# A change to a kernel

A Trainium2 kernel in raw Bass for eight cores. Each change is traced through the code before it is run; then its result is given, and at the end why.

## The inputs

The reference program's inputs, by name, type and shape, before any split over the cores:

~~~text
L0_attn_hidden_states: float32 [4, 512, 512]
L0_attn_Wq: float32 [512, 512]
L0_attn_Wkv: float32 [512, 32]
L0_attn_Wo: float32 [512, 512]
L0_ffn_route_w: float32 [8, 512]
L0_ffn_A: float32 [8, 16, 512]
L0_ffn_Bw: float32 [8, 512, 16]
L1_attn_w_qkv: float32 [1536, 512]
L1_attn_b_qkv: float32 [1536]
L1_attn_w_out: float32 [512, 512]
L1_attn_b_out: float32 [512]
L1_ffn_W_base: float32 [512, 512]
L1_ffn_b_base: float32 [512]
L1_ffn_lora_A: float32 [16, 8, 512]
L1_ffn_lora_B: float32 [16, 512, 8]
L1_ffn_router_W: float32 [16, 512]
L1_ffn_router_b: float32 [16]
L1_ffn_domain_prior: float32 [16]
L1_ffn_active: int32 [4]
~~~

## The kernel

This version passes the check below. Parts that the changes do not touch are left out, as marked.

~~~python
from contextlib import ExitStack
import numpy as np
import concourse.bass as bass
from concourse import mybir
F32 = mybir.dt.float32
F32R = mybir.dt.float32r
BF16 = mybir.dt.bfloat16
I32 = mybir.dt.int32
ALU = mybir.AluOpType
ACT = mybir.ActivationFunctionType
AX = mybir.AxisListType
CORES = 8
P = 128
BATCH, SEQ, D = 4, 512, 512
SHARERS = CORES // BATCH
KC = D // P
QT = SEQ // P
OWN = P // SHARERS
OWN_SEQ = SEQ // SHARERS
OT = OWN_SEQ // P
HEADS, HD = 32, 16
# ... lines 22 to 26 left out
SCORE_SCALE = HD ** -0.5
RSQRT_MAGIC = 1597463007.0
SIGN_BIT = -2.0 ** 31
UH = 4
# ... lines 31 to 40 stand in the diff
GATED = E0 * R0 + E0
PICKED = Z1 + A1
GROUPS = [(0, 1), (2, 3)]
OWN_GROUPS = [(0,), (1,)]
OTHERS = {"s": "select", "p": "pick", "c": "cut", "k": "project", "n": "rest"}
# ... lines 46 to 52 left out
def merged(steps, groups, order):
    at = {g: iter(steps) for g in "AB"}
    for g in order:
        if g in at:
            yield next(at[g]), groups["AB".index(g)]
# ... lines 58 to 61 left out
class Attention:
    def __init__(self, tag, own_k, width, groups, half, pieces, done_with, first, views=None):
        self.first = first
        self.tag, self.own_k, self.width, self.half = tag, own_k, width, half
        self.queries = width * QT
        self.rows = self.queries // P
        self.groups = groups
        self.pieces = pieces
# ... lines 70 to 78 left out
        self.at = {item: i for i, item in enumerate(order)}
# ... lines 80 to 83 left out
ATT0 = Attention(
# ... lines 85 to 87 left out
ATT1 = Attention(
# ... lines 89 to 92 left out
def macaron(nc, w, out):
    ctx = ExitStack()
    def sb(name, shape, dt=F32, c=ctx):
        return c.enter_context(nc.sbuf_tensor(name, shape, dt))
    def ps(name, shape, dt=F32):
        return ctx.enter_context(nc.psum_tensor(name, shape, dt))
    def sem(name):
        return ctx.enter_context(nc.semaphore(name))
    def sems(tag, names):
        return {n: sem(tag + n) for n in names.split()}
    def split(name, shape, c=ctx):
        return sb(name + "_high", shape, F32R, c), sb(name + "_low", shape, F32R, c)
    def dram(name, shape, dt=F32):
        return nc.dram_tensor(name, shape, dt, kind="Internal").ap()
    with ctx:
        x = sb("x", [P, QT, D])
        act_high, act_low = split("act", [P, KC, SEQ])
# ... lines 110 to 120 left out
        b_qk1 = sb("b_qk1", [P, 2 * CHUNKS])
        b_o1 = sb("b_o1", [P, D])
        b_v1 = sb("b_v1", [P, CHUNKS])
        sums = sb("sums", [P, 2, SEQ // HD])
        neg_max = sb("neg_max", [P, QT, UH])
# ... lines 126 to 132 stand in the diff
        number8 = sb("number8", [P, E0])
        mx, pick = sb("mx", [P, QT]), sb("pick", [P, QT])
        hit, gate = sb("hit", [P, QT, E0]), sb("gate", [P, QT, E0])
        lg, ex, al = (sb(n, [P, QT, A1]) for n in ("lg", "ex", "al"))
        nm, sm, rs = (sb(n, [P, QT]) for n in ("nm", "sm", "rs"))
        wz = sb("wz", [P, QT, Z1])
        def shared(first, then):
            made = []
            sizes = [sum((2 if t == BF16 else 4) * int(np.prod(s[1:])) for _, s, t in each) for each in (first, then)]
            with ExitStack() as c:
                made.append([sb(n, s, t, c) for n, s, t in first])
            with ExitStack() as c:
                made.append([sb(n, s, t, c) for n, s, t in then])
            sb(first[0][0] + "_place", [P, max(sizes) // 4])
            return made
        def pair(name, shape):
            return [(name + "_high", shape, F32R), (name + "_low", shape, F32R)]
# ... lines 150 to 163 stand in the diff
        w_v1, w_k1 = kv1[0:2], kv1[2:4]
        half_w = [P, KC, D // 2]
        first, then = shared(
            pair("w_q0", full) + pair("w_kv0", [P, KC, KV_COLS])
            + [("Qs0", [USED, STACKS, UH, SEQ], BF16)] + pair("w_o0", full)
            + [("staged", half_w, F32)] + pair("cut", half_w),
            pair("w_base", full) + [("gap", [P, D + P], F32)]
            + [("Qs1", [USED, STACKS, UH, OWN_SEQ], BF16), ("Ks1", [USED, STACKS, UH, SEQ], BF16)] + pair("w_q1", full))
        w_q0, w_kv0, Qs0, w_o0, staged, cut = first[0:2], first[2:4], first[4], first[5:7], first[7], first[8:10]
        w_base, Qs1, Ks1, w_q1 = then[0:2], then[3], then[4], then[5:7]
# ... lines 174 to 180 left out
        (lora_a, lora_b), (o_raw,) = shared([("lora_a", [P, D], F32), ("lora_b", [P, D], F32)], [("o_raw", [P, 2, SEQ], F32)])
        (rout,), (wzT,) = shared([("rout", [E1, D], F32)], [("wzT", [Z1 + 1, QT, P], F32)])
        rb, prior, lprior = sb("rb", [E1, 1]), sb("prior", [E1, 1]), sb("lprior", [E1, 1])
        bias_bc, ones16 = sb("bias_bc", [E1, P]), sb("ones16", [E1, P])
        Y = [ps(f"Y{t}", [P, 512]) for t in range(QT)]
# ... lines 186 to 194 stand in the diff
        got_raw0 = [sem("got_" + n) for n in ("wkv0", "wq0", "wo0")]
        got_ar0, got_b0, got_key_rows, got_slope, got_pos, got_rows, got_raw1, got_bias = (
            sem(n) for n in ("got_ar0", "got_b0", "got_key_rows", "got_slope", "got_pos", "got_rows", "got_raw1", "got_bias"))
        iotas, made_masks, zeroed, key_cut, slope_cut, slope_wide, keys_in = (
            sem(n) for n in ("iotas", "made_masks", "zeroed", "key_cut", "slope_cut", "slope_wide", "keys_in"))
        high0, low0, masks, s_pick, prior_log, picked, pick_read, pick_low = (
            sem(n) for n in ("high0", "low0", "masks", "s_pick", "prior_log", "picked", "pick_read", "pick_low"))
        got_staged, split1, cut_stored = sem("got_staged"), sem("split1"), sem("cut_stored")
        cut_in = {n: sem(n + "_in") for n in cut_dram}
        keys1_in, ones_in, own_in, stored = (
            sem(n) for n in ("keys1_in", "ones_in", "own_in", "stored"))
        ln_names = "s_ln xhat xt_ready xt_high "
        F = {"a_": sems("ab_", ln_names + "up_done s_gate wh_done wt_ready wt_done y_ready x_done"),
             "c_": sems("cd_", ln_names + "xt_low z_ready s_gate s_mix lg_done ex_done wz_done wt_ready wt_done y_ready x_done"),
             "p_": sems("pq_", ln_names + "xt_low v_ready v_done")}
        F.update({"b_": F["a_"], "d_": F["c_"], "q_": F["p_"]})
        def nth(tag, t):
# ... lines 212 to 221 stand in the diff
        HEAD0 = [("Q", 0), ("K", 0)] + [("Q", c) for c in range(1, CHUNKS)]
        HEAD1 = [(kind, c) for c in range(CHUNKS) for kind in "KQ"]
        BANKS0 = [Z[0], Z[3], Z[1], Z[2], Y[3]]
        BANKS1 = [Z[0], Z[2], Z[1], Z[3], Y[3]]
        START = steps_of("a_", FFN0) + steps_of("p_", ("ln", "T"))
        MIDDLE = [("m_", "out")] + steps_of("b_", FFN0) + steps_of("c_", FFN1) + steps_of("q_", ("ln", "T", "V"))
        LAST = [("h_", "out")] + steps_of("d_", FFN1)
# ... lines 229 to 231 left out
        def tile_of(t):
            return slice(t * P, (t + 1) * P)
        def x_of(tag):
            return x_own if tag == "d_" else x
        def head_items(at):
# ... lines 237 to 247 stand in the diff
            if not at.own_k:
                return buf[:, 0:len(members), :]
            each = at.views[kt]
            if len(members) == each:
                return buf[:, 0, 0:each * wide].rearrange("p (j w) -> p j w", w=wide)
            return buf[:, :, 0:each * wide].rearrange("p i (j w) -> p i j w", w=wide)
        def probs_of(at, kt, members):
            if not at.own_k:
                return probs[kt % 2][:, (members[0] - kt) * UH * P:(members[-1] + 1 - kt) * UH * P].rearrange("p (b w) -> p b w", w=UH * P)
            wide = at.queries - kt * at.width
            view = probs[kt % 2][:, 0:UH * wide].rearrange("p (j w) -> p j w", w=wide)
            each = at.views[kt]
            return view if each == len(members) else view.rearrange("p (i j) w -> p i j w", j=each)
        def probs_for(at, kt, j):
            wide = at.queries - kt * at.width
            if at.own_k:
                return probs[kt % 2][:, j * wide:(j + 1) * wide]
            return probs[kt % 2][:, 0:UH * wide].rearrange("p (b j w) -> p b j w", j=UH, w=P)[:, :, j, :]
        def item_read(eng, at, item):
            s = AT[at.tag]
            if item[0] == "M":
                eng.wait_ge(s["rows_out"], item[1] + 1)
# ... lines 270 to 286 stand in the diff
            return Ks1[0:rows, n % STACKS, j, cols] if at.own_k else k_all[0:rows, cols]
        with nc.Block() as block:
            @block.tensor
            def _(pe):
                def products(dst, factors, start=True, stop=True):
                    for i, (a, b) in enumerate(factors):
                        last = pe.matmul(dst, a, b, start=start and i == 0, stop=stop and i == len(factors) - 1)
# ... lines 294 to 302 left out
                def keep_busy(count):
                    for _ in range(count):
                        pe.matmul(Z[3].rearrange("p (k q) -> p k q", q=P), identb[:],
                                  identb[:].unsqueeze(1).broadcast_to([P, 512 // P, P]), start=True, stop=True)
# ... lines 307 to 360 left out
                def output(at, t, chunks):
                    s, weights = AT[at.tag], w_o1 if at.own_k else w_o0
                    pe.wait_ge(s["norm_done"], chunks[-1] + 1 + (t if chunks[-1] == CHUNKS - 1 else 0))
                    if chunks[0] == 0:
                        if t == QT - 1:
                            pe.wait_ge(s["o_done"], UNITS)
                        if t == 0:
                            for item in at.items[-TURNS:]:
                                item_read(pe, at, item)
                            if at.own_k:
# ... lines 371 to 374 left out
                    last = products(Y[t][:], thrice(act_cols(tile_of(t)), lambda k: (weights[0][:, k, :], weights[1][:, k, :]), chunks),
                                    start=chunks[0] == 0, stop=chunks[-1] == CHUNKS - 1)
                    if chunks[-1] == CHUNKS - 1:
                        last.then_inc(s["out_done"], 1)
                run = {"T": turn_rows, "up": up, "down": down, "z": low_rank, "base": base, "experts": experts, "V": values_of_tile}
                def step(tag, name, tiles):
                    for t in tiles:
                        if name == "turn":
                            (turn_gated if tag in ("a_", "b_") else turn_mixed)(tag, t)
                        elif name == "out":
                            output(ATT0 if tag == "m_" else ATT1, t, range(CHUNKS - 1, CHUNKS))
                        elif name in run:
                            run[name](tag, t)
                def project(at, i, kind, c, tokens=slice(0, SEQ)):
                    s = AT[at.tag]
                    cols = slice(c * P, (c + 1) * P)
                    if not at.own_k:
                        weights = w_kv0 if kind == "K" else w_q0
                        cols = slice(0, KV_COLS) if kind == "K" else cols
                    else:
                        weights = w_k1 if kind == "K" else w_q1
                    if at.own_k and kind == "Q":
                        moving = lambda k: tuple(a[:, k, :].rearrange("p (t q) -> p t q", q=P)[:, :, 0:OWN] for a in (act_high, act_low))
                        tokens = slice(0, at.queries)
                    else:
# ... lines 400 to 405 stand in the diff
                        last.then_inc(s["proj"], 1)
                def max_scores(at, n, lo, hi):
                    s = AT[at.tag]
                    for g in range(lo, hi):
# ... lines 410 to 414 left out
                        qt, heads = at.groups[g]
                        wide, mask = at.keys(g), causal_own if at.own_k else causal
                        masked = SHARERS * P if at.own_k else P
                        view = turning[at.at[item] % 3][:, 0:len(heads) * wide].rearrange("p (h k) -> p h k", k=wide)
                        for i, j in enumerate(heads):
                            pe.matmul(view[:, i, :], queries(at, n)[0:MAX0, j, tile_of(qt)],
                                      keys(at, n, j, MAX0, slice(0, wide)), start=i == 0, stop=False)
                        pe.matmul(view[:, :, wide - masked:wide], identb[:],
                                  mask[:].unsqueeze(1).broadcast_to([P, len(heads), masked]),
                                  start=False, stop=True).then_inc(s["ready"], 1)
                def max_rows(at, n):
                    s, item = AT[at.tag], ("M", n)
                    pe.wait_ge(s["max_split"], n + 1)
                    item_read(pe, at, at.items[at.at[item] - 3])
                    rows = PARTS * UH * at.rows
                    pe.matmul(turning[at.at[item] % TURNS][0:rows, 0:P], nm_parts[:, 0:rows], identb[:], start=True, stop=True
                              ).then_inc(s["ready"], 1)
                def scores(at, n, i):
                    s, NP = AT[at.tag], len(at.pieces)
                    kt, members = at.pieces[i]
                    if i == 0:
                        pe.wait_ge(s["max_in"], (n + 1) * 16)
                    if n * NP + i >= 2:
                        pe.wait_ge(s["exp_done"], n * NP + i - 1)
                    if at.own_k:
                        each, wide = at.views[kt], at.queries - kt * at.width
# ... lines 441 to 456 left out
                    last.then_inc(s["s_ready"], 1)
                def values(at, n, kt):
                    s, NP = AT[at.tag], len(at.pieces)
                    pe.wait_ge(s["exp_done"], n * NP + at.done_with[kt])
                    if kt == 0 and n > 0:
                        pe.wait_ge(s["o_done"], n)
# ... lines 463 to 466 left out
                    last.then_inc(s["pv_done"], 1)
                def gather(at, n):
                    s, r = AT[at.tag], (n % 2) * UH * HD
                    pe.wait_ge(s["o_done"], n + 1)
# ... lines 471 to 474 left out
                def units(at):
                    G, NP, s = len(at.groups), len(at.pieces), AT[at.tag]
                    mid = (at.half + G + 1) // 2
# ... lines 478 to 480 left out
                    pe.wait_ge(AT[at.tag]["lo_done"], len(head_items(at)))
# ... lines 482 to 518 left out
                    pe.wait_ge(s["exp_done"], UNITS * NP)
# ... lines 520 to 534 left out
                def project_group(tiles):
# ... lines 536 to 539 left out
                    order = range(ATT0.first)
                    if tiles == GROUPS[0]:
                        order = sorted(order, key=lambda i: HEAD0[i][0] != "K")
                    for i in order:
                        kind, c = HEAD0[i]
                        pe.wait_ge(high0, 1 if kind == "K" else 2)
                        pe.wait_ge(low0, 1 if kind == "K" else 2)
                        project(ATT0, i, kind, c, slice(tiles[0] * P, (tiles[-1] + 1) * P))
# ... lines 548 to 555 left out
                s = AT["m_"]
                for i in range(ATT0.first, len(HEAD0)):
                    project(ATT0, i, *HEAD0[i])
                pe.wait_ge(s["rest_done"], HEAD0.index(("K", 0)) + 1)
                pe.wait_ge(s["v_in"], 1)
                for t in range(QT):
# ... lines 562 to 568 stand in the diff
                pe.wait_ge(s["v_read"], 1)
                units(ATT0)
                first_half = slice(0, len(GROUPS[0]) * P)
                for (tag, name), tiles in merged(MIDDLE, GROUPS, MIDDLE_ORDER):
                    step(tag, name, tiles)
                    if tag == "project":
# ... lines 575 to 577 left out
                        for i in EARLY_KEYS:
                            project(ATT1, i, *HEAD1[i], first_half)
                s = AT["h_"]
                pe.wait_ge(split1, SPLIT_AT["w_k1"])
                pe.wait_ge(cut_in["w_q1"], 32)
                for i, (kind, c) in enumerate(HEAD1):
                    if i == QT:
                        pe.wait_ge(F["q_"]["v_done"], QT)
# ... lines 586 to 591 stand in the diff
                for (tag, name), tiles in merged(LAST, OWN_GROUPS, LAST_ORDER):
                    step(tag, name, tiles)
            @block.scalar
            def _(act):
                def take_rows(tag, t):
                    s = F[tag]
                    act.wait_ge(s["xt_ready"], nth(tag, t))
                    act.copy((xT if tag in ("a_", "b_") else act_high)[:, :, tile_of(t)],
                             Y[t][:].rearrange("p (k q) -> p k q", k=KC)).then_inc(s["xt_high"], 1)
                def take_turned(tag, t):
                    s = F[tag]
                    act.wait_ge(s["wt_ready"], nth(tag, t))
                    if tag in ("a_", "b_"):
                        act.copy(whT[:, t, :], Y[t][:, 0:P]).then_inc(s["wt_done"], 1)
                    else:
                        act.copy(wzT[0:Z1, t, :], Z[t][0:Z1, 0:P]).then_inc(s["wt_done"], 1)
                def take_values(tag, t):
                    s = F[tag]
                    act.wait_ge(s["v_ready"], t + 1)
                    act.copy(vv1[:, t, :, :, 0], Y[t][:].rearrange("p (h d) -> p h d", h=HEADS)).then_inc(s["v_done"], 1)
                def exp_logits(tag, t):
                    s = F[tag]
                    act.wait_ge(s["lg_done"], nth(tag, t))
                    act.activation(ex[:, t, :], lg[:, t, :], ACT.Exp, bias=nm[:, t:t + 1],
                                   accum_out=sm[:, t:t + 1]).then_inc(s["ex_done"], 1)
                run = {"V": take_values, "T": take_rows, "turn": take_turned, "z": exp_logits}
                def step(tag, name, tiles):
                    for t in tiles:
# ... lines 620 to 644 stand in the diff
                        act.wait_ge(s["max_in"], n * 16)
                    act.wait_ge(s["ready"], at.at[("M", n)] + 1)
                    rows = PARTS * UH * at.rows
                    act.copy(nm_rows[0:rows, :], turning[at.at[("M", n)] % TURNS][0:rows, 0:P]).then_inc(s["rows_out"], 1)
                def exps(at, n, i):
                    s, NP = AT[at.tag], len(at.pieces)
                    kt, members = at.pieces[i]
                    if n * QT + kt >= 2:
                        act.wait_ge(s["pv_done"], n * QT + kt - 1)
                    act.wait_ge(s["s_ready"], n * NP + i + 1)
                    act.activation(probs_of(at, kt, members), scores_view(at, i), ACT.Exp, scale=SCORE_SCALE).then_inc(s["exp_done"], 1)
                def units(at):
                    s, NP = AT[at.tag], len(at.pieces)
                    copy_max(at, 0)
                    for n in range(UNITS):
                        for i in range(NP - 2):
                            exps(at, n, i)
                        if n + 1 < UNITS:
                            copy_max(at, n + 1)
                        exps(at, n, NP - 2)
                        exps(at, n, NP - 1)
                        if n >= 2:
                            act.wait_ge(s["packed"][n % 2], (n // 2) * 32)
                        act.wait_ge(s["pv_done"], (n + 1) * QT)
# ... lines 669 to 675 stand in the diff
                    if tag == "cut":
                        for i, (m, (h, _)) in enumerate(((kv0, w_kv0), (q0, w_q0))):
                            act.wait_ge(got_raw0[i], 16)
                            act.copy(h[:], m[:]).then_inc(high0, 1)
# ... lines 680 to 682 left out
                    if tag == "pick":
                        act.wait_ge(picked, 1)
                        act.copy(w_z1[0][:].rearrange("p k m -> p (k m)"), Z[0][:, 0:KC * PICKED]).then_inc(pick_read, 1)
                        act.wait_ge(picked, 2)
                        act.copy(w_b1[0:Z1, :], Z[1][0:Z1, :]).then_inc(pick_read, 1)
                        act.wait_ge(picked, 3)
                        act.copy(gate_b[:], Z[2][:, 0:A1]).then_inc(pick_read, 1)
                for i, (kind, c) in enumerate(HEAD0):
                    high(ATT0, i, kind, c)
                units(ATT0)
# ... lines 693 to 695 left out
                for i, (kind, c) in enumerate(HEAD1):
                    high(ATT1, i, kind, c)
                units(ATT1)
# ... lines 699 to 701 left out
            def _(dve):
                V_SCALE = (1024.0 / 27.0) ** 2
                LN = 9
                def norm(tag, tiles):
# ... lines 706 to 712 left out
                    def statistics(t, v, y, a):
                        if tag == "a_":
                            dve.wait_ge(got_x[t], 16)
                        elif tag in ("b_", "d_"):
                            dve.wait_ge(AT["m_" if tag == "b_" else "h_"]["x_done"], t + 1)
# ... lines 718 to 774 left out
                def mix(tag, tiles):
# ... lines 776 to 780 left out
                    for j, t in enumerate(tiles):
                        dve.wait_ge(s["s_mix"], base + j + 1)
                        dve.tensor_scalar(al[:, t, :], ex[:, t, :], rs[:, t:t + 1], 2.0, ALU.mult, ALU.mult).then_inc(s["s_mix"], 1)
                    for j, t in enumerate(tiles):
                        dve.wait_ge(s["s_mix"], base + G + j + 1)
                        dve.tensor_tensor(wz[:, t, :].rearrange("p (a r) -> p a r", a=A1),
                                          Z[t][:, 0:Z1].rearrange("p (a r) -> p a r", a=A1),
                                          al[:, t, :].unsqueeze(2).broadcast_to([P, A1, R1]), ALU.mult).then_inc(s["wz_done"], 1)
                def add_output(tag, tiles):
                    s = AT[tag]
                    for t in tiles:
                        xt = (x_own if tag == "h_" else x)[:, t, :]
                        dve.wait_ge(s["out_done"], t + 1)
                        if tag == "h_":
                            dve.wait_ge(s["s_bias"], t + 1)
                        dve.tensor_tensor(xt, Y[t][:], xt, ALU.add).then_inc(s["x_done"], 1)
                run = {"ln": norm, "T": low_rows, "up": route, "down": add_half, "z": logits, "base": mix,
# ... lines 798 to 814 stand in the diff
                    else:
                        dve.tensor_tensor(left, src, h, ALU.subtract).then_inc(s["rest_done"], 1)
                    dve.wait_ge(s["rest_done"], i + 1)
                    dve.wait_ge(s["mid_done"], i + 1)
                    dve.tensor_tensor(l, left, m, ALU.subtract).then_inc(s["lo_done"], 1)
                def maxima(at, n, lo, hi):
                    s = AT[at.tag]
                    for g in range(lo, hi):
                        item = ("A", n, g)
                        dve.wait_ge(s["ready"], at.at[item] + 1)
                        if g == 0 and n > 0:
                            dve.wait_ge(s["max_split"], n)
                        qt, heads = at.groups[g]
                        m, wide = len(heads), at.keys(g)
                        dve.tensor_reduce(neg_max[:, qt, heads[0]:heads[0] + m],
                                          turning[at.at[item] % 3][:, 0:m * wide].rearrange("p (h k) -> p h k", h=m),
                                          AX.X, ALU.max, negate=True).then_inc(s["bank_read"], 1)
                def split_max(at, n):
                    s = AT[at.tag]
                    parts = nm_parts[:, 0:PARTS * UH * at.rows].rearrange("p (i h t) -> p i t h", i=PARTS, h=UH)
                    found, left = neg_max[:, 0:at.rows, :], nm_rest[:, 0:at.rows, :]
                    item_read(dve, at, ("A", n, len(at.groups) - 1))
                    if n > 0:
                        dve.wait_ge(s["ready"], at.at[("M", n - 1)] + 1)
                    dve.tensor_copy(parts[:, 0], found).then_inc(s["s_split"], 1)
                    dve.wait_ge(s["s_split"], 3 * n + 1)
                    dve.tensor_tensor(left, found, parts[:, 0], ALU.subtract).then_inc(s["s_split"], 1)
                    dve.wait_ge(s["s_split"], 3 * n + 2)
                    dve.tensor_copy(parts[:, 1], left).then_inc(s["s_split"], 1)
                    dve.wait_ge(s["s_split"], 3 * n + 3)
                    dve.tensor_tensor(parts[:, 2], left, parts[:, 1], ALU.subtract).then_inc(s["max_split"], 1)
# ... lines 846 to 854 left out
                def normalise(at, c, src, cols, inverses, k):
                    s, o = AT[at.tag], oT[:, c % 2, cols]
                    h, l = act_high[:, c, cols], act_low[:, c, cols]
                    dve.tensor_tensor(o, src, den[:, inverses, cols], ALU.mult).then_inc(s["s_norm"], 1)
# ... lines 859 to 936 left out
                dve.tensor_copy(slope_parts[:, 0:1], slope_rest[:]).then_inc(slope_cut, 1)
                dve.wait_ge(slope_cut, 2)
                dve.tensor_tensor(slope_rest[:], slope_rest[:], slope_parts[:, 0:1], ALU.subtract).then_inc(slope_cut, 1)
                dve.wait_ge(slope_cut, 3)
                dve.tensor_copy(slope_parts[:, 1:2], slope_rest[:]).then_inc(slope_cut, 1)
                dve.wait_ge(slope_cut, 4)
                dve.tensor_tensor(slope_parts[:, 2:3], slope_rest[:], slope_parts[:, 1:2], ALU.subtract).then_inc(slope_cut, 1)
# ... lines 944 to 961 left out
                for i in range(ATT0.first):
                    if i == 2:
                        dve.wait_ge(s["v_ready"], 1)
                        dve.tensor_copy(vv0[:, :, :, 0], Z[3][:, 0:QT * HD].rearrange("p (t d) -> p t d", t=QT)).then_inc(s["v_read"], 1)
# ... lines 966 to 979 left out
            def _(pool):
# ... lines 981 to 985 left out
                def split_half(i):
# ... lines 987 to 994 left out
                    if name == "w_base":
                        pool.wait_ge(AT["m_"]["proj"], len(HEAD0))
# ... lines 997 to 1016 left out
                pool.memset(vv0[:, :, :, 1], 1.0).then_inc(ones_in, 1)
                pool.wait_ge(got_key_rows, 16)
                pool.tensor_copy(key_parts[:, 0, :], key_rows[0:1, :]).then_inc(key_cut, 1)
                pool.wait_ge(key_cut, 1)
                pool.tensor_tensor(key_parts[:, 1, :], key_rows[0:1, :], key_parts[:, 0, :], ALU.subtract).then_inc(key_cut, 1)
                pool.memset(key_parts[:, 2, :], 1.0).then_inc(key_cut, 1)
# ... lines 1023 to 1027 left out
                pool.tensor_tensor(w_o0[1][:], o0[:], w_o0[0][:].bitcast(F32), ALU.subtract).then_inc(low0, 1)
                pool.wait_ge(low0, 3)
                for i in range(len(HALVES)):
                    split_half(i)
# ... lines 1032 to 1053 stand in the diff
                    sp.dma_start(queries(at, n)[MAX0:USED, :, :], nm_rows[0:rows, :]).then_inc(s["max_in"], 16)
                def pack(at, n):
                    s, c, r = AT[at.tag], n // 2, (n % 2) * UH * HD
                    rows = slice(r, r + UH * HD)
# ... lines 1058 to 1060 left out
                    sp.wait_ge(s["o_done"], n + 1)
                    sp.dma_start(sums[rows, c % 2, 0:at.queries // HD], o_raw[1:P:2 * HD, n % 2, 0:at.queries]
                                 ).then_inc(s["packed"][n % 2], 16)
                    sp.dma_start(oT[rows, c % 2, 0:at.queries], o_raw[0:P:2, n % 2, 0:at.queries]).then_inc(s["packed"][n % 2], 16)
                def store_inverses(at, c):
                    s = AT[at.tag]
                    sp.wait_ge(s["inverted"], c + 1)
                    sp.dma_start(inv_dram[at.tag][c].rearrange("h (d q) -> (h d) q", d=HD), sums[:, c % 2, 0:at.queries // HD]
                                 ).then_inc(s["inv_out"], 16)
                def load_inverses(at, c):
# ... lines 1071 to 1074 left out
                    sp.dma_start(den[:, 0, 0:at.queries], inv_dram[at.tag][c].unsqueeze(1).broadcast_to([CH, HD, at.queries])
                                 ).then_inc(s["inv_in"], 16)
                def units(at):
                    load_max(at, 0)
                    for n in range(UNITS):
                        if n + 1 < UNITS:
                            load_max(at, n + 1)
                        if at.own_k and 1 <= n <= KC:
# ... lines 1083 to 1093 left out
                        if n // 2 < CHUNKS - 1:
                            pack(at, n)
                for k in range(2):
                    sp.dma_start(slope[:, k, :], w["slopes"][:, k, :, 0:HD]).then_inc(got_slope, 16)
                sp.dma_start(key_rows[:], w["key_rows"]).then_inc(got_key_rows, 16)
# ... lines 1099 to 1115 left out
                sp.dma_start(b_qk1[:], w["bqk1"]).then_inc(got_bias, 16)
                sp.dma_start(b_v1[:], w["bv1"]).then_inc(got_bias, 16)
                sp.dma_start(b_o1[:], w["bo1"].partition_broadcast(P)).then_inc(got_bias, 16)
                sp.wait_ge(key_cut, 3)
                for k in range(3):
# ... lines 1121 to 1165 stand in the diff
                    sp.dma_start(out[t], x_own[:, t, :]).then_inc(stored, 16)
                sp.wait_ge(stored, OT * 16)
HALVES = [("w_q1", 0), ("w_v1", 0), ("w_q1", 1), ("w_v1", 1), ("w_o1", 0), ("w_k1", 0), ("w_o1", 1), ("w_k1", 1),
          ("w_base", 0), ("w_base", 1)]
SPLIT_AT = {name: 2 * (HALVES.index((name, 1)) + 1) for name, _ in HALVES}
PICKS = 16
def kernel(**inputs):
# ... lines 1173 to 1175 left out
    def by_dim(m):
        return m.reshape(*m.shape[:-1], CHUNKS, CH, HD).swapaxes(-1, -2).reshape(m.shape)
# ... lines 1178 to 1180 left out
    slopes = (HD ** 0.5 * 2.0 ** (-0.25 * np.arange(1, HEADS + 1))).astype(np.float32)
    hi = (slopes.view(np.uint32) & np.uint32(0xFFFFF000)).view(np.float32)
    same = {
# ... lines 1184 to 1186 left out
        "wkv0": np.concatenate([kv[:, :HD]] * 3 + [np.zeros_like(kv[:, :HD]), kv[:, HD:]], axis=1),
# ... lines 1188 to 1192 left out
        "bqk1": np.concatenate([by_dim(b_qkv[:D]), by_dim(b_qkv[D:2 * D])]).reshape(2 * CHUNKS, P).T,
        "bv1": b_qkv[2 * D:].reshape(CHUNKS, P).T,
# ... lines 1195 to 1226 left out
    rows = np.stack([r.results[c]["out_x"] for c in range(CORES)]).reshape(BATCH, SHARERS, QT, OWN, D)
    return np.ascontiguousarray(rows.transpose(0, 2, 1, 3, 4).reshape(BATCH, SEQ, D))
~~~

## The check

Each version is built for the chip and then run in the instruction-level simulator with its race detector on. The run must end, and the outputs must be finite and agree with the reference within bounds. A version can fail by a data race, a semaphore race, a deadlock, NaN or inf, wrong values, a read of memory that it has not written, or a refusal by the build. The simulator fills memory that was never written with NaN and refuses most reads of bytes that still belong to an earlier tile.

## Change 1, to the kernel above

~~~diff
--- before.py
+++ after.py
@@ -31,10 +31,11 @@
 UNITS = HEADS // UH
 CH = P // HD
 CHUNKS = HEADS // CH
-STACKS = 6
+STACKS = 5
 PARTS = 3
-SLOPE0 = 6 * HD
-MAX0 = SLOPE0 + 6
+TERMS = 6
+SLOPE0 = TERMS * HD
+MAX0 = SLOPE0 + TERMS
 USED = MAX0 + PARTS
 V0 = 64
 KV_COLS = V0 + HD
@@ -126,7 +127,7 @@
         nm_parts = sb("nm_parts", [P, PARTS * UH * QT], BF16)
         nm_rest = sb("nm_rest", [P, QT, UH])
         nm_rows = sb("nm_rows", [PARTS * UH * QT, P], BF16)
-        key_rows, key_parts = sb("key_rows", [4, SEQ]), sb("key_parts", [1, 3, SEQ], BF16)
+        key_parts = sb("key_parts", [1, 3, SEQ], BF16)
         slope, slope_rest = sb("slope", [HEADS, 2, HD]), sb("slope_rest", [HEADS, 1])
         slope_parts = sb("slope_parts", [HEADS, PARTS], BF16)
         rest = sb("rest", [P, SEQ])
@@ -150,14 +151,15 @@
         full = [P, KC, D]
         (w_ar0, w_b0), (x_own,) = shared([("w_ar0", [P, KC, GATED], F32), ("w_b0", [P, D], F32)],
                                          [("x_own", [P, OT, D], F32)])
-        (q_parts0,), (q_parts1, k_parts1) = shared([("q_parts0", [P, 2 * PARTS, SEQ], BF16)],
-                                                   [("q_parts1", [P, 2 * PARTS, OWN_SEQ], BF16), ("k_parts1", [P, 2 * PARTS, SEQ], BF16)])
+        (q_parts0,), (q_parts1, k_parts1) = shared([("q_parts0", [P, 2 * TERMS, SEQ], BF16)],
+                                                   [("q_parts1", [P, 2 * TERMS, OWN_SEQ], BF16), ("k_parts1", [P, 2 * TERMS, SEQ], BF16)])
         (xhat,), (oT, den) = shared([("xhat", [P, QT, D], F32)], [("oT", [P, 2, SEQ], F32), ("den", [P, 2, SEQ], F32)])
         (xT, wh, whT), probs = shared([("xT", [P, KC, SEQ], F32), ("wh", [P, QT, E0 * R0], F32), ("whT", [P, QT, P], F32)],
                                       [("probs0", [P, UH * SEQ], F32), ("probs1", [P, UH * (SEQ - P)], F32)])
-        (k_all, v_first, vv0, k_parts0, slope_rows), (vv1,) = shared(
-            [("k_all", [USED, SEQ], BF16), ("v_first", [KV_COLS, SEQ], F32), ("vv0", [P, QT, HD, 2], F32),
-             ("k_parts0", [3 * HD, 2, SEQ], BF16), ("slope_rows", [HEADS, USED - SLOPE0, SEQ], BF16)],
+        k_all = sb("k_all", [USED, SEQ], BF16)
+        (key_rows, v_first, vv0, k_parts0, slope_rows), (vv1,) = shared(
+            [("key_rows", [4, SEQ], F32), ("v_first", [KV_COLS, SEQ], F32), ("vv0", [P, QT, HD, 2], F32),
+             ("k_parts0", [HD, TERMS, SEQ], BF16), ("slope_rows", [HEADS, TERMS, SEQ], BF16)],
             [("vv1", [P, QT, HEADS, HD, 2], F32)])
         (q0, kv0, o0), kv1 = shared([("w_q0", full, F32), ("w_kv0", [P, KC, KV_COLS], F32), ("w_o0", full, F32)],
                                     pair("w_v1", full) + pair("w_k1", full))
@@ -186,9 +188,7 @@
         pS = [ps(f"S{i}", [P, 2, 512]) for i in range(2)]
         Z = [pS[t // 2][:, t % 2, :] for t in range(QT)]
         turning, pO = Y[0:3], Y[3]
-        spread_q = {"m_": dram("spread_q0", (CHUNKS, USED, CH, SEQ), BF16),
-                    "h_": dram("spread_q1", (CHUNKS, USED, CH, OWN_SEQ), BF16)}
-        spread_k = dram("spread_k", (CHUNKS, USED, CH, SEQ), BF16)
+        slope_dram = dram("slope_terms", (TERMS, HEADS, SEQ), BF16)
         inv_dram = {"m_": dram("inv0", (CHUNKS, CH, SEQ)), "h_": dram("inv1", (CHUNKS, CH, OWN_SEQ))}
         cut_dram = {n: dram(n + "_cut", (2, P, KC, D)) for n in ("w_q1", "w_o1")}
         got_x = [sem(f"got_x{t}") for t in range(QT)]
@@ -212,10 +212,9 @@
             return t + 1 + (QT if tag in ("b_", "d_", "q_") else 0)
         AT = {}
         for at in (ATT0, ATT1):
-            s = sems(at.tag, "proj hi_done rest_done mid_done lo_done ready bank_read s_split max_split rows_out max_in s_ready exp_done pv_done o_done "
+            s = sems(at.tag, "proj hi_done rest_done mid_done lo_done again_done ready bank_read s_split max_split rows_out max_in s_ready exp_done pv_done o_done "
                              "gathered inverted inv_out inv_in norm_done s_norm out_done x_done " + ("s_bias" if at.own_k else "kv_in v_in v_ready v_read"))
-            s["spread_out"] = [sem(f"{at.tag}spread_out{i}") for i in range(2)]
-            s["keys_out"] = [sem(f"{at.tag}keys_out{i}") for i in range(2 if at.own_k else 0)]
+            s["keys_loaded"] = [sem(f"{at.tag}keys_loaded{i}") for i in range(STACKS if at.own_k else 0)]
             s["loaded"] = [sem(f"{at.tag}loaded{i}") for i in range(STACKS)]
             s["packed"] = [sem(f"{at.tag}packed{i}") for i in range(2)]
             AT[at.tag] = s
@@ -237,11 +236,21 @@
             return HEAD1 if at.own_k else HEAD0
         def head_bank(at, i):
             return (BANKS1 if at.own_k else BANKS0)[i % len(BANKS0)]
-        def part(at, kind, c, i):
-            return chunk_parts(at, kind, c)[:, i, :]
-        def chunk_parts(at, kind, c):
-            parts = q_parts0 if not at.own_k else q_parts1 if kind == "Q" else k_parts1
-            return parts[:, PARTS * (c % 2):PARTS * (c % 2 + 1), :]
+        Q_TERMS, K_TERMS = ((0, 3, 5), (1, 4), (2,)), ((0, 1, 2), (3, 4), (5,))
+        def term(at, kind, c, i):
+            buffer, wide = slice(TERMS * (c % 2), TERMS * (c % 2 + 1)), at.queries if kind == "Q" else SEQ
+            if not at.own_k:
+                slots = q_parts0[:, buffer] if kind == "Q" else k_parts0
+            else:
+                slots = (q_parts1 if kind == "Q" else k_parts1)[:, buffer]
+            return slots[:, i, 0:wide]
+        def terms(at, kind, c, slots):
+            buffer = TERMS * (c % 2)
+            if not at.own_k:
+                parts = q_parts0[:, buffer:buffer + TERMS] if kind == "Q" else k_parts0
+            else:
+                parts = (q_parts1 if kind == "Q" else k_parts1)[:, buffer:buffer + TERMS]
+            return parts[:, slots[0]:slots[-1] + 1:slots[1] - slots[0] if len(slots) > 1 else 1]
         def scores_view(at, i):
             kt, members = at.pieces[i]
             buf, wide = pS[i % 2], at.queries - kt * at.width
@@ -270,17 +279,20 @@
             else:
                 eng.wait_ge(s["bank_read"], at.max_at[item] + 1)
         def stack_loaded(eng, at, n):
-            loads = 2 if at.own_k else 1
-            eng.wait_ge(AT[at.tag]["loaded"][n % STACKS], (n // STACKS + 1) * loads * 16)
-        def store_parts(eng, at, i, kind, c):
+            eng.wait_ge(AT[at.tag]["loaded"][n % STACKS], (n // STACKS + 1) * (UH + 1) * 16)
+            if at.own_k:
+                eng.wait_ge(AT[at.tag]["keys_loaded"][n % STACKS], (n // STACKS + 1) * UH * 16)
+        def terms_done(eng, at, i):
             eng.wait_ge(AT[at.tag]["lo_done"], i + 1)
-            parts = chunk_parts(at, kind, c)
-            for row, first, count in ((0, 0, 3), (3, 1, 2), (5, 2, 1)):
-                if kind == "Q":
-                    src, spread, out_sem = parts[:, 0:count, :], spread_q[at.tag], AT[at.tag]["spread_out"][c % 2]
-                else:
-                    src, spread, out_sem = parts[:, first:first + 1, :].broadcast_to([P, count, SEQ]), spread_k, AT[at.tag]["keys_out"][c % 2]
-                eng.dma_start(spread[c, row * HD:(row + count) * HD].rearrange("(i d) h t -> (d h) i t", d=HD), src).then_inc(out_sem, 16)
+            eng.wait_ge(AT[at.tag]["again_done"], 2 * (i + 1))
+        def stack_free(eng, at, n):
+            if n >= STACKS:
+                eng.wait_ge(AT[at.tag]["s_ready"], (n - STACKS + 1) * len(at.pieces))
+        def load_heads(eng, at, n, kind, stack, out_sem):
+            for j in range(UH):
+                h, buffer = (n % 2) * UH + j, TERMS * (n // 2 % 2)
+                parts = q_parts0 if not at.own_k else q_parts1 if kind == "Q" else k_parts1
+                eng.dma_start(stack[0:SLOPE0, n % STACKS, j, :], parts[h::CH, buffer:buffer + TERMS, :]).then_inc(out_sem, 16)
         def queries(at, n):
             return (Qs1 if at.own_k else Qs0)[:, n % STACKS]
         def keys(at, n, j, rows, cols):
@@ -400,6 +412,7 @@
                         moving = lambda k: (act_high[:, k, tokens], act_low[:, k, tokens])
                     if i >= len(BANKS0):
                         pe.wait_ge(s["rest_done"], i - len(BANKS0) + 1)
+                        pe.wait_ge(s["again_done"], 2 * (i - len(BANKS0)) + 1)
                     last = products(head_bank(at, i)[0:cols.stop - cols.start, tokens],
                                     thrice(lambda k: (weights[0][:, k, cols], weights[1][:, k, cols]), moving))
                     if tokens.stop == (at.queries if kind == "Q" else SEQ):
@@ -562,7 +575,7 @@
                     last = pe.transpose(Z[3][:, t * HD:(t + 1) * HD],
                                         v_first[V0:KV_COLS, tile_of(t)], ident[V0:KV_COLS, V0:KV_COLS])
                 last.then_inc(s["v_ready"], 1)
-                pe.wait_ge(s["kv_in"], 2 * 16)
+                pe.wait_ge(s["kv_in"], 16)
                 pe.wait_ge(keys_in, 3 * 16)
                 pe.wait_ge(masks, 4)
                 pe.wait_ge(ones_in, 1)
@@ -586,6 +599,7 @@
                     if i >= ATT1.first:
                         if i == ATT1.first:
                             pe.wait_ge(ones_in, 1 + QT)
+                            pe.wait_ge(keys1_in, 16)
                         max_scores(ATT1, 0, 0, TURNS)
                     project(ATT1, i, kind, c, slice(first_half.stop, SEQ) if i in EARLY_KEYS else slice(0, SEQ))
                 units(ATT1)
@@ -620,25 +634,28 @@
                         if name in run:
                             run[name](tag, t)
                 def high(at, i, kind, c):
-                    s = AT[at.tag]
+                    s, slots = AT[at.tag], Q_TERMS if kind == "Q" else K_TERMS
+                    rows, wide = slice(0, HD if kind == "K" and not at.own_k else P), at.queries if kind == "Q" else SEQ
                     act.wait_ge(s["proj"], i + 1)
+                    if c >= 2:
+                        for n in (2 * c - 4, 2 * c - 3):
+                            if kind == "Q":
+                                act.wait_ge(s["loaded"][n], (UH + 1) * 16)
+                            else:
+                                act.wait_ge(s["keys_loaded"][n], UH * 16)
+                    src = head_bank(at, i)[rows, 0:wide]
+                    if at.own_k:
+                        col = c + (CHUNKS if kind == "K" else 0)
+                        copy = lambda dst, m: act.activation(dst, m, ACT.Identity, bias=b_qk1[:, col:col + 1])
+                    else:
+                        copy = lambda dst, m: act.copy(dst, m)
+                    copy(term(at, kind, c, slots[0][0]), src).then_inc(s["hi_done"], 1)
+                    copy(terms(at, kind, c, slots[0][1:]), src.unsqueeze(1).broadcast_to([rows.stop, 2, wide])).then_inc(s["again_done"], 1)
                     if not at.own_k and kind == "K":
-                        act.copy(k_all[0:3 * HD, :], head_bank(at, i)[0:3 * HD, :]).then_inc(s["hi_done"], 1)
                         act.copy(v_first[V0:KV_COLS, :], head_bank(at, i)[V0:KV_COLS, :]).then_inc(s["v_in"], 1)
-                        mid, left = k_parts0[:, 0, :], rest[0:3 * HD, :]
-                    else:
-                        if c >= 2:
-                            act.wait_ge(s["spread_out" if kind == "Q" else "keys_out"][c % 2], PARTS * 16)
-                        wide = at.queries if kind == "Q" else SEQ
-                        src = head_bank(at, i)[:, 0:wide]
-                        if at.own_k:
-                            col = c + (CHUNKS if kind == "K" else 0)
-                            act.activation(part(at, kind, c, 0), src, ACT.Identity, bias=b_qk1[:, col:col + 1]).then_inc(s["hi_done"], 1)
-                        else:
-                            act.copy(part(at, kind, c, 0), src).then_inc(s["hi_done"], 1)
-                        mid, left = part(at, kind, c, 1), rest[:, 0:wide]
                     act.wait_ge(s["rest_done"], i + 1)
-                    act.copy(mid, left).then_inc(s["mid_done"], 1)
+                    act.copy(term(at, kind, c, slots[1][0]), rest[rows, 0:wide]).then_inc(s["mid_done"], 1)
+                    act.copy(term(at, kind, c, slots[1][1]), rest[rows, 0:wide]).then_inc(s["again_done"], 1)
                 def copy_max(at, n):
                     s = AT[at.tag]
                     if n > 0:
@@ -669,7 +686,7 @@
                         act.copy(o_raw[:, n % 2, 0:at.queries], pO[:, 0:at.queries]).then_inc(s["o_done"], 1)
                 act.wait_ge(slope_cut, 5)
                 act.copy(slope_rows[:].rearrange("h (k i) t -> h k i t", i=PARTS),
-                         slope_parts[:].unsqueeze(1).unsqueeze(3).broadcast_to([HEADS, (USED - SLOPE0) // PARTS, PARTS, SEQ])
+                         slope_parts[:].unsqueeze(1).unsqueeze(3).broadcast_to([HEADS, TERMS // PARTS, PARTS, SEQ])
                          ).then_inc(slope_wide, 1)
                 for (tag, name), tiles in merged(START, GROUPS, START_ORDER):
                     step(tag, name, tiles)
@@ -798,17 +815,14 @@
                        "experts": add_half, "out": add_output}
                 nothing = lambda tag, tiles: None
                 def low(at, i, kind, c):
-                    s = AT[at.tag]
+                    s, slots = AT[at.tag], Q_TERMS if kind == "Q" else K_TERMS
+                    rows, wide = slice(0, HD if kind == "K" and not at.own_k else P), at.queries if kind == "Q" else SEQ
+                    h, m, l = (term(at, kind, c, slots[k][0]) for k in range(PARTS))
+                    src, left = head_bank(at, i)[rows, 0:wide], rest[rows, 0:wide]
                     dve.wait_ge(s["hi_done"], i + 1)
-                    if not at.own_k and kind == "K":
-                        wide, rows = SEQ, slice(0, 3 * HD)
-                        h, m, l = k_all[rows, :], k_parts0[:, 0, :], k_parts0[:, 1, :]
-                    else:
-                        wide, rows = at.queries if kind == "Q" else SEQ, slice(0, P)
-                        h, m, l = (part(at, kind, c, k) for k in range(PARTS))
-                    src, left = head_bank(at, i)[rows, 0:wide], rest[rows, 0:wide]
                     if i:
                         dve.wait_ge(s["lo_done"], i)
+                        dve.wait_ge(s["again_done"], 2 * i)
                     if at.own_k:
                         col = c + (CHUNKS if kind == "K" else 0)
                         dve.scalar_tensor_tensor(left, src, b_qk1[:, col:col + 1], h, ALU.add, ALU.subtract).then_inc(s["rest_done"], 1)
@@ -1032,22 +1046,22 @@
                 pool.wait_ge(AT["m_"]["out_done"], QT)
                 for t in range(QT):
                     pool.memset(vv1[:, t, :, :, 1], 1.0).then_inc(ones_in, 1)
-                for i, (kind, c) in enumerate(HEAD1):
-                    if kind == "K":
-                        store_parts(pool, ATT1, i, kind, c)
+                for n in range(UNITS):
+                    terms_done(pool, ATT1, HEAD1.index(("K", n // 2)))
+                    if n == 0:
+                        pool.wait_ge(AT["m_"]["out_done"], QT)
+                    stack_free(pool, ATT1, n)
+                    load_heads(pool, ATT1, n, "K", Ks1, AT["h_"]["keys_loaded"][n % STACKS])
             @block.sync
             def _(sp):
                 def chunks(name):
                     return w[name].rearrange("(c p) m -> p c m", p=P)
                 def load_stack(at, n):
-                    s, c, heads = AT[at.tag], n // 2, slice((n % 2) * UH, (n % 2 + 1) * UH)
-                    if n >= STACKS:
-                        sp.wait_ge(s["s_ready"], (n - STACKS + 1) * len(at.pieces))
-                    sp.wait_ge(s["spread_out"][c % 2], PARTS * (c // 2 + 1) * 16)
-                    sp.dma_start(queries(at, n), spread_q[at.tag][c, :, heads, :]).then_inc(s["loaded"][n % STACKS], 16)
-                    if at.own_k:
-                        sp.wait_ge(s["keys_out"][c % 2], PARTS * (c // 2 + 1) * 16)
-                        sp.dma_start(Ks1[:, n % STACKS], spread_k[c, :, heads, :]).then_inc(s["loaded"][n % STACKS], 16)
+                    s, stack = AT[at.tag], Qs1 if at.own_k else Qs0
+                    stack_free(sp, at, n)
+                    terms_done(sp, at, head_items(at).index(("Q", n // 2)))
+                    load_heads(sp, at, n, "Q", stack, s["loaded"][n % STACKS])
+                    sp.dma_start(stack[SLOPE0:MAX0, n % STACKS], slope_dram[:, n * UH:(n + 1) * UH, 0:at.queries]).then_inc(s["loaded"][n % STACKS], 16)
                 def load_max(at, n):
                     s, rows = AT[at.tag], PARTS * UH * at.rows
                     sp.wait_ge(s["rows_out"], n + 1)
@@ -1121,45 +1135,27 @@
                     sp.dma_start(k_all[SLOPE0 + k * PARTS:SLOPE0 + (k + 1) * PARTS, :],
                                  key_parts[:, k:k + 1, :].broadcast_to([1, PARTS, SEQ])).then_inc(keys_in, 16)
                 sp.wait_ge(slope_wide, 1)
-                for c in range(CHUNKS):
-                    for tag in spread_q:
-                        sp.dma_start(spread_q[tag][c, SLOPE0:USED].rearrange("k h t -> h k t"),
-                                     slope_rows[c * CH:(c + 1) * CH, :, 0:spread_q[tag].shape[3]]).then_inc(got_rows, 16)
-                sp.wait_ge(keys_in, 3 * 16)
-                for c in range(CHUNKS):
-                    sp.dma_start(spread_k[c, SLOPE0:USED], k_all[SLOPE0:USED, :].unsqueeze(1).broadcast_to([USED - SLOPE0, CH, SEQ])
-                                 ).then_inc(keys1_in, 16)
+                sp.dma_start(slope_dram.rearrange("k h t -> h k t"), slope_rows[:]).then_inc(got_rows, 16)
                 s = AT["m_"]
-                sp.wait_ge(got_rows, 2 * CHUNKS * 16)
-                for i, (kind, c) in enumerate(HEAD0):
-                    if kind == "K":
-                        sp.wait_ge(s["mid_done"], i + 1)
-                        sp.dma_start(k_all[3 * HD:5 * HD, :], k_parts0[0:2 * HD, 0, :]).then_inc(s["kv_in"], 16)
-                        sp.wait_ge(s["lo_done"], i + 1)
-                        sp.dma_start(k_all[5 * HD:6 * HD, :], k_parts0[0:HD, 1, :]).then_inc(s["kv_in"], 16)
-                        load_stack(ATT0, 0)
-                        load_stack(ATT0, 1)
-                    else:
-                        store_parts(sp, ATT0, i, kind, c)
-                        if 0 < c and 2 * c < STACKS:
-                            load_stack(ATT0, 2 * c)
-                            load_stack(ATT0, 2 * c + 1)
+                sp.wait_ge(got_rows, 16)
+                load_stack(ATT0, 0)
+                terms_done(sp, ATT0, HEAD0.index(("K", 0)))
+                sp.dma_start(k_all[0:SLOPE0, :], k_parts0[:]).then_inc(s["kv_in"], 16)
+                for n in range(1, STACKS):
+                    load_stack(ATT0, n)
                 units(ATT0)
                 sp.wait_ge(s["out_done"], QT)
                 sp.wait_ge(cut_stored, len(cut_dram) * 2 * 32)
                 sp.wait_ge(split1, 2 * len(HALVES))
                 for p in range(2):
                     sp.dma_start(w_q1[p][:].bitcast(F32), cut_dram["w_q1"][p]).then_inc(cut_in["w_q1"], 16)
-                sp.wait_ge(keys1_in, CHUNKS * 16)
+                sp.dma_start(Ks1[SLOPE0:USED].rearrange("k n j t -> k (n j) t"),
+                             k_all[SLOPE0:USED, :].unsqueeze(1).broadcast_to([USED - SLOPE0, STACKS * UH, SEQ])).then_inc(keys1_in, 16)
                 for t in range(QT):
                     sp.wait_ge(F["c_"]["x_done"], t + 1)
                     sp.dma_start(x_own[(t % SHARERS) * OWN:(t % SHARERS + 1) * OWN, t // SHARERS, :], x[0:OWN, t, :]).then_inc(own_in, 16)
-                for i, (kind, c) in enumerate(HEAD1):
-                    if kind == "Q":
-                        store_parts(sp, ATT1, i, kind, c)
-                        for n in (2 * c, 2 * c + 1):
-                            if n < STACKS:
-                                load_stack(ATT1, n)
+                for n in range(STACKS):
+                    load_stack(ATT1, n)
                 units(ATT1)
                 for t in range(OT):
                     sp.wait_ge(F["d_"]["x_done"], nth("d_", t))
~~~

### Trace

1. The diff, in order.
- Constants: `STACKS` 6 to 5, `TERMS = 6`; `SLOPE0` 96, `MAX0` 102 and `USED` 105 keep their values.
- Tiles: `key_rows` moves into the place of `vv1`, `k_all` moves out of it; `q_parts0/1`, `k_parts1` and `k_parts0` grow; `slope_rows` shrinks to 6 rows.
- DRAM: `spread_q` and `spread_k` go, `slope_dram` (6, 32, 512) comes.
- Semaphores: `again_done` and `keys_loaded` come, `spread_out` and `keys_out` go.
- Helpers: `term`, `terms`, `terms_done`, `stack_free`, `load_heads`.
- PE: a bank wait on `again_done`, `kv_in` 16, `keys1_in` 16.
- ACT `high` and DVE `low` write and read six slots.
- Pool and SP: direct SBUF loads of stacks, and one fill of the rows from 96 of `Ks1`.

2. Slots. Q holds h in 0, 3, 5, m in 1, 4 and l in 2. K holds h in 0, 1, 2, m in 3, 4 and l in 5. The products by slot are hh, mh, lh, hm, mm, hl, the six wanted. `terms` for Q gives `3:6:2`, which is slots 3 and 5; for K it gives `1:3:1`, slots 1 and 2. Both match a source broadcast to `[rows, 2, wide]`. All six slots have a writer: hi copy, doubled copy, two mid copies, DVE `l`.

3. Row order. `parts[h::CH, ...]` has partitions h, h+8, ..., 16 of them, times 6 slots; it fills 96 rows as row = 6d + slot. For ATT0 keys, `k_all[0:SLOPE0]` takes `k_parts0[:]` `[16, 6, 512]`, again 6d + slot. `by_dim` puts dim d of head h on partition 8d + h. Both sides agree. The partition step sits in dim 0 of the source, and the destination has one row dim, so the Trainium skill's DMA warning about whole-partition steps in later dims is not met. Source and destination element counts are both 96 * 512, or both 96 * 256 for ATT1's queries.

4. Rows 96 to 104. The key side is `keys_in`: 3 DMAs of 3 rows, high, low, ones. The query side is `slope_dram`, slope parts repeated twice, for 96 to 101; rows 102 to 104 come from `load_max`. `max_scores` reads only `0:MAX0`, so it never reads unfilled maximum rows. `scores` waits on `max_in`. For unit n, heads 4n to 4n+3 are taken from `slope_dram`, which matches chunk n // 2 and offset (n % 2) * 4.

5. Does SP read `k_all[SLOPE0:USED]` for `Ks1` without a wait on `keys_in`, since `sp.wait_ge(keys_in, 3 * 16)` was removed? SP first passes `sp.wait_ge(s["out_done"], QT)`. PE has `pe.wait_ge(keys_in, 3 * 16)` before `units(ATT0)`, and `out_done` comes later. The order holds through PE. `k_all` now has its own place, so the `vv1` memsets do not destroy these rows.

6. Loads in ATT0. `load_stack(ATT0, 0)` waits for `lo_done` 1 and `again_done` 2. The keys wait for 2 and 4. Stacks 1, 2, 3, 4 need Q0, Q1, Q1, Q2, at indices 0, 2, 2, 3. ACT at Q2 waits for `loaded[0]` and `loaded[1]` at 80, that is 4 head loads and 1 slope load; both are issued before stack 4. At Q3 it waits for `loaded[2]` and `loaded[3]`. No cycle appears. Reusing buffer 0 for chunk 2 is thus ordered behind its reads.

7. Refill. Unit 5 goes to slot 0. `stack_free` waits for `s_ready` of 1 * NP, and PE reached it only after `stack_loaded` saw 80; the next target is 160. All increments of the first fill have landed before any of the second is issued. The call that issues units 5 to 7 on SP is in lines left out.

8. ATT1. Pool waits for K indices 0, 0, 2, 2, 4 for n = 0 to 4. `high` K2 waits for `keys_loaded[0]` and `[1]` at 64; K3 waits for `[2]` and `[3]`. Pool issues those without needing K2. Unit 5 waits for `s_ready`; unit 6 follows in Pool order with K3 at index 6. PE's early `max_scores` needs stack 0, `keys_loaded[0]` and `keys1_in`. No cycle appears.

9. PSUM. The doubled copy is a new bank reader. Reuse at i = 5 waits for `rest_done` 1 and `again_done` 1; i = 7 waits for 3 and 5, the first doubled copy of head 2. The K0 bank `Z[3]` takes the v transposes: `v_in` is incremented by an ACT copy placed after the doubled copy, and the Trainium skill states that ScalarE's queue is strict FIFO. Scores write `Z` after `lo_done` 5, which needs `mid_done` 5, later on ACT than every doubled copy.

10. `rest`. The second mid copy reads it after `mid_done`. The next `low` waits for `again_done` 2*i: 2 at i = 1, 8 at i = 4. Overwriting is closed. Between the attentions, `hi_done` of ATT1 comes from a later ACT instruction.

11. Overlays. The first layout: `w_q0` 16384, `w_kv0` 2560, so `Qs0` starts at 18944 and ends at 39424; `w_o0` ends at 55808, `staged` at 59904, `cut` at 68096. The second: `Qs1` 18944 to 29184, `Ks1` to 49664, `w_q1` to 66048. `Ks1` and `w_q1` cross `w_o0`; `w_q1` crosses `staged` and `cut`. SP waits for `out_done`, `cut_stored` and `split1`; Pool waits for `out_done` before its key loads. `w_base` stays over `w_q0`. The `parts1` tiles over `q_parts0` are written after ACT's ATT0 units, whose `s_ready` came after all loads.

12. The `vv1` place: `key_rows`, `k_parts0` and `slope_rows` must be dead at the memsets. The printed reads end before `out_done`: `slope_rows` by `got_rows`, `k_parts0` by `kv_in`, and `key_parts` feeds `keys_in`.

13. Space per partition: the stack place goes from 72192 to 68096, -4096. The parts place goes from 9216 to 18432, +9216. `key_rows` alone -2048, `k_all` alone +1024. The `vv1` place: first set 2048 + 2048 + 512 + 6144 + 6144 = 16896 against 16384, +512. Net +4608 bytes. The declarations in lines 110 to 120 and 174 to 180 are left out, so the total cannot be formed; this stays open. Semaphores change by -6 -2 +2 +5 = -1.

14. Weighing. No certain fault was found. The riskiest new access is the late read of `k_all[SLOPE0:USED]` into `Ks1`, closed by `sp.wait_ge(s["out_done"], QT)` behind PE's `keys_in` wait. The next is the doubled bank copy, closed by the added `again_done` wait. What remains is the 4608 bytes of growth and the hidden refill call. The forecast is a pass.

Verdict before the run: it passes the check (chance of passing: 73 in 100).

### Result

The version failed with a data race.

~~~text
PsumBankConflict: PSUM bank conflict (core 0): DVE READ(S0) and the earlier Activation READ(S0) both use PSUM bank 4, partitions 0-31, and nothing orders them: the earlier instruction is Activation instruction #21 and engine DVE is only synchronized with Activation instructions through #20.
Prior Instruction I-2208 : ACT TensorCopy out=[dt.bfloat16@q_parts0_set+1536:[[6144, 128], [1024, 2], [1, 512]]] in=[dt.float32@S0_set:[[1024, 128], [0, 2], [1, 512]]]  update:S[m_again_done]++1
Current Instruction I-2967 : DVE TensorTensor wait:S[m_hi_done]>=1 out=[dt.float32@rest_set:[[512, 128], [1, 512]]] in=[dt.float32@S0_set:[[1024, 128], [1, 512]], dt.bfloat16@q_parts0_set:[[6144, 128], [1, 512]]] op=AluOpType.subtract  update:S[m_rest_done]++1
~~~

## Trying a fix

The message names the first `low`: DVE's subtraction (I-2967) reads bank `S0`, partitions 0-31, after `m_hi_done` 1, while ACT's doubled copy (I-2208, Activation #21) may still read that bank. In `high` the first copy increments `hi_done`; the next instruction copies the same `src` to slots 3 and 5 and increments `again_done`. DVE is synchronized only through #20. For i > 0 it waits for `again_done` 2*i, which covers the previous item only. The added doubled copy, read from `src`, set this off; step 9 of the trace checked bank reuse by PE only. A repair can put DVE's bank read after this item's doubled copy, count 2*i + 1, for every i. Waiting in `low` serves queries, keys and both attentions. Moving `hi_done` would need the reordering of two counts.

~~~diff
--- before.py
+++ after.py
@@ -823,5 +823,5 @@
                     if i:
                         dve.wait_ge(s["lo_done"], i)
-                        dve.wait_ge(s["again_done"], 2 * i)
+                    dve.wait_ge(s["again_done"], 2 * i + 1)
                     if at.own_k:
                         col = c + (CHUNKS if kind == "K" else 0)
~~~

Count 2*i + 1 is reached by the doubled copy, which precedes ACT's wait for `rest_done`, so no cycle arises; it also covers the previous item's last read of `rest`. The key item's `v_first` copy reads partitions 64 to 79, another quadrant than DVE's rows 0 to 15. The build passed, so space is settled. The run stopped early, so a fault in the stack loads, the `Ks1` fill or the left-out refill call may still be hidden. Chance of passing: 77 in 100.

The patched version passed the check.

The patched version passed the same check, though it was not run on a chip. The patch cures the fault: every `low` now reads the bank after its own item's doubled copy. The only overlap that it removes is the one between those two reads, which was the fault. PE's added `again_done` wait now looks redundant behind `rest_done`, which no run tested. "covers the previous item only" is inexact: `2 * i` covers both counts of every earlier item.

## Why change 1 failed

The deciding rule is in the Trainium skill's PSUM page, and the message applies it: ScalarE and VectorE on one bank and quadrant collide, read against read included. Before the change, the only ACT read of the quadrants that DVE uses was the copy that increments `hi_done`, so that one count was enough. The `v_first` copy came after it, but on partitions 64 to 79, another quadrant than the rows 0 to 47 that DVE then read.

A chip can be harmed whenever the two reads overlap. The skill page measured ScalarE read with VectorE read raising `PSUM_COLLISION`, status 1004, with colliding readers mostly getting wrong data.

The trace in hindsight. The forecast was wrong. Step 9 is the step that failed. It wrote "The doubled copy is a new bank reader" and then tested only PE's later writes to the bank. It never set that reader against the DVE read in `low`. Step 10 looked at `rest` and `again_done` at `2*i`, which is the very wait that stops one count short, yet did not ask about `src`. The printed `dve.wait_ge(s["hi_done"], i + 1)` beside the `.then_inc(s["hi_done"], 1)` on the first copy alone would have shown the gap.

Step 14 called the doubled bank copy closed by the added `again_done` wait; that wait is on PE and does nothing for DVE.

In step 11 the sentence that Pool's key loads are behind `out_done` holds, and the patched version's pass showed no second fault. Step 13's net of +4608 bytes recounts correctly, and the build accepted it.

To carry over. When a change adds a second PSUM read on one engine after the instruction whose increment releases another engine to the same bank and quadrant, check that the added read and the other engine's access are ordered, by a wait on the added read or by another order. Count read against read as a bank conflict between ScalarE and VectorE when they share a quadrant.
